# Per-group transpose-back, normalisation and output projection of the self-attention, moved into the score/probability pipeline

A Trainium2 kernel in raw Bass, reviewed for correctness before it was run.

## The reference

~~~python
import numpy as np
import jax
import jax.numpy as jnp
def _softmax(x, axis=-1):
    return jax.nn.softmax(x, axis=axis)
def _gelu(x):
    return jax.nn.gelu(x, approximate=True)
def _silu(x):
    return jax.nn.silu(x)
def _sigmoid(x):
    return jax.nn.sigmoid(x)
def _layernorm(x, axis=-1, eps=1e-05):
    m = jnp.mean(x, axis=axis, keepdims=True)
    v = jnp.var(x, axis=axis, keepdims=True)
    return (x - m) / jnp.sqrt(v + eps)
def _scatter_add(tgt, idx, src, axis=0):
    return tgt.at[idx].add(src)
def _segment_sum(src, seg, n):
    return jax.ops.segment_sum(src, seg, n)
kernel_name = 'mk_xattn_ffn_d1_seqx_r4_e53879'
def setup_inputs(seed: int=0):
    np.random.seed(seed)
    _w = jnp.asarray
    def _rec_inputs():
        import jax
        import jax.numpy as jnp
        _rk = jax.random.key(seed)
        x = -0.0003929 + 0.9999 * jax.random.normal(jax.random.fold_in(_rk, 1), (4, 512, 256), jnp.float32)
        _lenS = 512 - jax.random.randint(jax.random.fold_in(_rk, 7), (4,), 0, max(1, 512 // 4) + 1, jnp.int32)
        _lenS2 = 1601 - jax.random.randint(jax.random.fold_in(_rk, 8), (4,), 0, max(1, 1601 // 4) + 1, jnp.int32)
        _ctx_1024P = jax.random.normal(jax.random.fold_in(_rk, 11), (4, 16, 256), jnp.float32)
        _ctx_1024c = jax.random.dirichlet(jax.random.fold_in(_rk, 511), 0.3 * jnp.ones((16,), jnp.float32), (4, 1601))
        _ctx_1024t = jnp.einsum('bsk,bkd->bsd', _ctx_1024c, _ctx_1024P)
        _ctx_1024t = _ctx_1024t * jax.lax.rsqrt(jnp.mean(jnp.square(_ctx_1024t)) + 1e-12) * 0.953939
        ctx_1024 = 2.81802e-05 + 1.00001 * (_ctx_1024t + 0.3 * jax.random.normal(jax.random.fold_in(_rk, 611), (4, 1601, 256), jnp.float32))
        _validS = jnp.arange(512)[None, :] < _lenS[:, None]
        _validS2 = jnp.arange(1601)[None, :] < _lenS2[:, None]
        _causal = jnp.tril(jnp.ones((512, 512), dtype=bool))
        mask_S2_ik0 = jnp.where(_validS2[0], 0, 1).astype(jnp.int32)
        return (x, ctx_1024, mask_S2_ik0)
    x, ctx_1024, mask_S2_ik0 = _rec_inputs()
    def _L0_xattn_setup():
        import jax, jax.numpy as jnp
        import numpy as np
        DIM = 256
        NUM_HEADS = 8
        SCALE = (DIM // NUM_HEADS) ** (-0.5)
        key = jax.random.key(seed)
        k1, k2, k3, k4, k5, k6 = jax.random.split(key, 6)
        B, N, M, C = (8, 512, 512, DIM)
        x = jax.random.normal(k1, (B, N, C), dtype=jnp.float32)
        support = jax.random.normal(k2, (B, M, C), dtype=jnp.float32)
        attn_mask = jax.random.randint(k3, (M,), 0, 2, dtype=jnp.int32)
        qkv_w = jax.random.normal(k4, (3 * C, C), dtype=jnp.float32) * C ** (-0.5)
        proj_w = jax.random.normal(k5, (C, C), dtype=jnp.float32) * C ** (-0.5)
        proj_b = jax.random.normal(k6, (C,), dtype=jnp.float32) * 0.01
        return {'x': x, 'support': support, 'attn_mask': attn_mask, 'qkv_w': qkv_w, 'proj_w': proj_w, 'proj_b': proj_b}
    _L0_xattn_all = _L0_xattn_setup()
    _L0_xattn_in = {k: v for k, v in _L0_xattn_all.items() if k in ('qkv_w', 'proj_w', 'proj_b')}
    del _L0_xattn_all
    def _L0_ffn_setup():
        import jax, jax.numpy as jnp
        import numpy as np
        D = 256
        H = 16
        DK = D // H
        E = 8
        DFF = 4 * D
        TOPK = 2
        EPS = 1e-05
        def _layernorm(x, g, b):
            m = jnp.mean(x, axis=-1, keepdims=True)
            v = jnp.mean(jnp.square(x - m), axis=-1, keepdims=True)
            return (x - m) * jax.lax.rsqrt(v + EPS) * g + b
        key = jax.random.key(seed)
        ks = jax.random.split(key, 16)
        s_in = 1.0 / np.sqrt(D)
        s_ff = 1.0 / np.sqrt(DFF)
        return {'x': jax.random.normal(ks[0], (2, 512, D), dtype=jnp.float32), 'ln1_g': jnp.ones((D,), jnp.float32), 'ln1_b': jnp.zeros((D,), jnp.float32), 'w_qkv': jax.random.normal(ks[1], (D, 3 * D), jnp.float32) * s_in, 'b_qkv': jnp.zeros((3 * D,), jnp.float32), 'w_o': jax.random.normal(ks[2], (D, D), jnp.float32) * s_in, 'b_o': jnp.zeros((D,), jnp.float32), 'ln2_g': jnp.ones((D,), jnp.float32), 'ln2_b': jnp.zeros((D,), jnp.float32), 'gate_w': jax.random.normal(ks[3], (D, E), jnp.float32) * s_in, 'gate_b': jnp.zeros((E,), jnp.float32), 'W1': jax.random.normal(ks[4], (E, D, DFF), jnp.float32) * s_in, 'b1': jnp.zeros((E, DFF), jnp.float32), 'W2': jax.random.normal(ks[5], (E, DFF, D), jnp.float32) * s_ff, 'b2': jnp.zeros((E, D), jnp.float32)}
    _L0_ffn_all = _L0_ffn_setup()
    _L0_ffn_in = {k: v for k, v in _L0_ffn_all.items() if k in ('ln1_g', 'ln1_b', 'w_qkv', 'b_qkv', 'w_o', 'b_o', 'ln2_g', 'ln2_b', 'gate_w', 'gate_b', 'W1', 'b1', 'W2', 'b2')}
    del _L0_ffn_all
    return {'x': x, 'ctx_1024': ctx_1024, 'mask_S2_ik0': mask_S2_ik0, 'L0_xattn_qkv_w': _L0_xattn_in['qkv_w'], 'L0_xattn_proj_w': _L0_xattn_in['proj_w'], 'L0_xattn_proj_b': _L0_xattn_in['proj_b'], 'L0_ffn_ln1_g': _L0_ffn_in['ln1_g'], 'L0_ffn_ln1_b': _L0_ffn_in['ln1_b'], 'L0_ffn_w_qkv': _L0_ffn_in['w_qkv'], 'L0_ffn_b_qkv': _L0_ffn_in['b_qkv'], 'L0_ffn_w_o': _L0_ffn_in['w_o'], 'L0_ffn_b_o': _L0_ffn_in['b_o'], 'L0_ffn_ln2_g': _L0_ffn_in['ln2_g'], 'L0_ffn_ln2_b': _L0_ffn_in['ln2_b'], 'L0_ffn_gate_w': _L0_ffn_in['gate_w'], 'L0_ffn_gate_b': _L0_ffn_in['gate_b'], 'L0_ffn_W1': _L0_ffn_in['W1'], 'L0_ffn_b1': _L0_ffn_in['b1'], 'L0_ffn_W2': _L0_ffn_in['W2'], 'L0_ffn_b2': _L0_ffn_in['b2']}
def reference(x, ctx_1024, mask_S2_ik0, L0_xattn_qkv_w, L0_xattn_proj_w, L0_xattn_proj_b, L0_ffn_ln1_g, L0_ffn_ln1_b, L0_ffn_w_qkv, L0_ffn_b_qkv, L0_ffn_w_o, L0_ffn_b_o, L0_ffn_ln2_g, L0_ffn_ln2_b, L0_ffn_gate_w, L0_ffn_gate_b, L0_ffn_W1, L0_ffn_b1, L0_ffn_W2, L0_ffn_b2):
    import jax
    import jax.numpy as jnp
    def _L0_xattn_ref(x, support, attn_mask, qkv_w, proj_w, proj_b):
        import jax, jax.numpy as jnp
        import numpy as np
        DIM = 256
        NUM_HEADS = 8
        SCALE = (DIM // NUM_HEADS) ** (-0.5)
        B, N, C = x.shape
        wq, wk, wv = (qkv_w[:C], qkv_w[C:2 * C], qkv_w[2 * C:])
        q = jnp.einsum('bnc,dc->bnd', x, wq)
        k = jnp.einsum('bmc,dc->bmd', support, wk)
        v = jnp.einsum('bmc,dc->bmd', support, wv)
        attn = jnp.einsum('bnd,bmd->bnm', q, k) * SCALE
        attn = jax.nn.softmax(attn, axis=-1)
        attn = jnp.where(attn_mask[None, None, :] == 0, 0.0, attn)
        out = jnp.einsum('bnm,bmd->bnd', attn, v)
        out = jnp.swapaxes(out, 1, 2).reshape(B, N, C)
        out = jnp.einsum('bnc,dc->bnd', out, proj_w) + proj_b
        return out
    def _L0_ffn_ref(x, ln1_g, ln1_b, w_qkv, b_qkv, w_o, b_o, ln2_g, ln2_b, gate_w, gate_b, W1, b1, W2, b2):
        import jax, jax.numpy as jnp
        import numpy as np
        D = 256
        H = 16
        DK = D // H
        E = 8
        DFF = 4 * D
        TOPK = 2
        EPS = 1e-05
        def _layernorm(x, g, b):
            m = jnp.mean(x, axis=-1, keepdims=True)
            v = jnp.mean(jnp.square(x - m), axis=-1, keepdims=True)
            return (x - m) * jax.lax.rsqrt(v + EPS) * g + b
        B, S, _ = x.shape
        h = _layernorm(x, ln1_g, ln1_b)
        qkv = h @ w_qkv + b_qkv
        q, k, v = jnp.split(qkv, 3, axis=-1)
        q = q.reshape(B, S, H, DK)
        k = k.reshape(B, S, H, DK)
        v = v.reshape(B, S, H, DK)
        scores = jnp.einsum('bqhd,bkhd->bhqk', q, k) / np.sqrt(DK)
        attn = jax.nn.softmax(scores, axis=-1)
        o = jnp.einsum('bhqk,bkhd->bqhd', attn, v).reshape(B, S, D)
        x = x + o @ w_o + b_o
        h = _layernorm(x, ln2_g, ln2_b).reshape(B * S, D)
        logits = h @ gate_w + gate_b
        topv, topi = jax.lax.top_k(logits, TOPK)
        gw = jax.nn.softmax(topv, axis=-1)
        ew = jnp.sum(jax.nn.one_hot(topi, E, dtype=h.dtype) * gw[..., None], axis=1)
        hid = jax.nn.relu(jnp.einsum('td,edf->etf', h, W1) + b1[:, None, :])
        out_e = jnp.einsum('etf,efd->etd', hid, W2) + b2[:, None, :]
        moe = jnp.einsum('etd,te->td', out_e, ew)
        return x + moe.reshape(B, S, D)
    x = x + _L0_xattn_ref(_layernorm(x, axis=-1), ctx_1024, mask_S2_ik0, L0_xattn_qkv_w, L0_xattn_proj_w, L0_xattn_proj_b)
    x = x + _L0_ffn_ref(_layernorm(x, axis=-1), L0_ffn_ln1_g, L0_ffn_ln1_b, L0_ffn_w_qkv, L0_ffn_b_qkv, L0_ffn_w_o, L0_ffn_b_o, L0_ffn_ln2_g, L0_ffn_ln2_b, L0_ffn_gate_w, L0_ffn_gate_b, L0_ffn_W1, L0_ffn_b1, L0_ffn_W2, L0_ffn_b2)
    return x
_drawn_inputs = setup_inputs
def setup_inputs(seed=0):
    import zlib
    import numpy as np
    out = dict(_drawn_inputs(seed))
    spreads = {'L0_ffn_ln1_g': (1.0, 0.2),
     'L0_ffn_ln1_b': (0.0, 0.1),
     'L0_ffn_b_qkv': (0.0, 0.1),
     'L0_ffn_b_o': (0.0, 0.1),
     'L0_ffn_ln2_g': (1.0, 0.2),
     'L0_ffn_ln2_b': (0.0, 0.1),
     'L0_ffn_gate_b': (0.0, 0.1),
     'L0_ffn_b1': (0.0, 0.317),
     'L0_ffn_b2': (0.0, 0.1)}
    factors = {'L0_xattn_proj_b': 2.938}
    for name, (base, spread) in spreads.items():
        noise = np.random.default_rng([zlib.crc32(name.encode()), seed]).standard_normal(out[name].shape)
        drawn = base * np.exp(spread * noise) if base else spread * noise
        out[name] = jnp.asarray(drawn.astype(out[name].dtype))
    for name, factor in factors.items():
        out[name] = (out[name] * factor).astype(out[name].dtype)
    return out
~~~

## The kernel before

This version passed the check below.

Parts that the change does not touch are left out, as marked.

~~~python
from contextlib import ExitStack
import numpy as np
import concourse.bass as bass
from concourse import mybir
P = 128
F32 = mybir.dt.float32
F32R = mybir.dt.float32r
I32 = mybir.dt.int32
U32 = mybir.dt.uint32
ALU = mybir.AluOpType
ACT = mybir.ActivationFunctionType
AX = mybir.AxisListType.X
PASSES = ((1, 0), (0, 1), (0, 0))
def xattn_moe_kernel(nc, x, ctx_in, mask, qkv_w, proj_w, proj_b, ln1_g, ln1_b, w_qkv, b_qkv, w_o, b_o,
                     ln2_g, ln2_b, gate_w, gate_b, W1, b1, W2, b2, out):
    B, S, D = x.shape
    M = ctx_in.shape[1]
    E, _, DFF = W1.shape
    DC = D // P
    NT = S // P
    MT = -(-M // P)
    ML = M - (MT - 1) * P
    MG = -(-M // 512)
    H = 16
    DK = D // H
    HG = H // 4
    FT = DFF // P
    NB = B * NT
    XSCALE = float(D // 8) ** -0.5
    SSCALE = float(DK) ** -0.5
    EPS = 1e-5
# ... lines 32 to 37 left out
    with ExitStack() as keep:
# ... lines 39 to 42 left out
        def sb(name, shape, dt=F32, stack=keep):
            return stack.enter_context(nc.sbuf_tensor(unique(name), shape, dt))
        PS = keep.enter_context(nc.psum_tensor("banks", [P, 8, 512], F32))
# ... lines 46 to 71 left out
        x1_rows = nc.dram_tensor("x1_rows", (NB * P, D), F32).ap()
        x2_rows = nc.dram_tensor("x2_rows", (NB * P, D), F32).ap()
        BT = 2 * P
        BODY = 8
        NBLK = -(-(2 * NB * P // BT + E - 1) // BODY) * BODY
        sorted_in = nc.dram_tensor("sorted_in", ((NBLK + 2) * BT, D), F32).ap()
        sorted_out = nc.dram_tensor("sorted_out", (NBLK * BT, D), F32).ap()
        zeroed = keep.enter_context(nc.semaphore("zeroed"))
        ZR = (NBLK + 2) * BT // P
# ... lines 81 to 85 left out
        def semaphores(stack, names):
            made = {n: stack.enter_context(nc.semaphore(unique(n))) for n in names.split()}
# ... lines 88 to 219 left out
        with ExitStack() as bs:
# ... lines 221 to 249 left out
            def attention(b, more):
                with ExitStack() as st:
# ... lines 252 to 270 left out
                    with nc.Block() as block:
# ... lines 272 to 280 left out
                        def _(pool):
                            inverse_root(pool, s["stats"], s["inv"], 1)
                            for t in range(MT):
                                m = mrows(t)
                                pool.tensor_scalar(cm[0:m, 0, t, :], cn[0:m, t, :], mask01[0:m, t:t + 1], None,
                                                   ALU.mult).then_inc(s["cm_hi"], 1)
                            pool.wait_ge(s["xr_in"], 16)
                            for t in range(NT):
                                pool.tensor_tensor(xr[:, t, :], xr[:, t, :], pb_row[:, :], ALU.add).then_inc(s["xr_ready"], 1)
                        @block.tensor
                        def _(pe):
# ... lines 292 to 307 left out
                            for c in range(DC):
                                product(pe, bank(6 + c), lambda a, k: M_s[:, a, k, c * P:(c + 1) * P],
                                        lambda a, k: xnT[:, a, k, :], DC).then_inc(s["q_ps"], 1)
                            pe.wait_ge(s["q_lo"], DC)
                            pe.wait_ge(s["cT_lo"], len(groups))
                            def scores(t, g):
                                if t and g == 0:
                                    pe.wait_ge(s["p_ready"], t)
                                w = mcols(g) + mcols(g) % 2
                                ins = product(pe, PS[:, g, 0:w], lambda a, k: qT[:, a, k, t * P:(t + 1) * P],
# ... lines 318 to 320 left out
                            def turn_probs(t, g):
                                pe.wait_ge(s["p_ready"], t + 1)
                                n = t * MG + g
                                if n >= 2:
# ... lines 325 to 361 left out
                            for r in range(2):
                                pe.wait_ge(s["t_lo"], r + 1)
                                for c in range(DC):
                                    product(pe, PS[:, 2 * r + c, 0:D],
                                            lambda a, k: WvT_s[:, a, k, c * P:(c + 1) * P],
                                            lambda a, k: tT[:, a, r, k * D:(k + 1) * D], DC).then_inc(s["y_ps"], 1)
                        @block.scalar
                        def _(act):
                            def round_off(src, dst, ready, n, done):
                                act.wait_ge(ready, n)
                                act.activation(dst, src, ACT.Copy).then_inc(done, 1)
                            for n, (g, c) in enumerate(groups):
                                w = mcols(g)
# ... lines 375 to 379 left out
                            def exp(t):
                                act.wait_ge(s["s_max"], t + 1)
                                if t:
                                    act.wait_ge(s["pT_ps"], MG * t)
                                act.activation(pr[:, :], PS[:, 0:MG, :].rearrange("p g n -> p (g n)")[:, 0:M],
                                               ACT.Exp, bias=nb[:, t:t + 1], scale=XSCALE,
                                               accum_out=rs[:, t:t + 1]).then_inc(s["p_ready"], 1)
                            exp(0)
                            for t in range(NT):
# ... lines 389 to 406 left out
                        def _(dve):
# ... lines 408 to 410 left out
                            def remainder(src, hi, lo, ready, n, done):
                                dve.wait_ge(ready, n)
                                dve.tensor_tensor(lo, src, hi.bitcast(F32), ALU.subtract).then_inc(done, 1)
                            for n, (g, c) in enumerate(groups):
                                w = mcols(g)
# ... lines 416 to 422 left out
                            def row_max(t):
# ... lines 424 to 426 left out
                                dve.tensor_scalar(nb[:, t:t + 1], mx[:, t:t + 1], -XSCALE, None, ALU.mult)\
                                    .then_inc(s["s_max"], 1)
                            row_max(0)
                            for t in range(MT):
                                m = mrows(t)
                                dve.wait_ge(s["cm_hi"], t + 1)
                                dve.scalar_tensor_tensor(out=cm[0:m, 1, t, :], in0=cn[0:m, t, :],
                                                         scalar=mask01[0:m, t:t + 1],
                                                         in1=cm[0:m, 0, t, :].bitcast(F32), op0=ALU.mult,
                                                         op1=ALU.subtract).then_inc(s["cm_lo"], 1)
                            for t in range(NT):
                                for g in range(MG):
# ... lines 439 to 441 left out
                                    remainder(PS[0:m, 4 + n % 2, 0:k * P],
                                              pT[0:m, 0, 4 * g:4 * g + k, :].rearrange("p t n -> p (t n)"),
                                              pT[0:m, 1, 4 * g:4 * g + k, :].rearrange("p t n -> p (t n)"),
                                              s["pT_hi"], n + 1, s["pT_lo"])
                                dve.wait_ge(s["p_ready"], t + 1)
                                dve.reciprocal(ri[:, t:t + 1], rs[:, t:t + 1]).then_inc(s["ac_inv"], 1)
                                if t + 1 < NT:
                                    row_max(t + 1)
                                dve.wait_ge(s["ac_hi"], t + 1)
                                dve.scalar_tensor_tensor(out=ac[:, 1, t, :], in0=PS[:, 6 + t % 2, 0:D],
                                                         scalar=ri[:, t:t + 1], in1=ac[:, 0, t, :].bitcast(F32),
                                                         op0=ALU.mult, op1=ALU.subtract).then_inc(s["ac_lo"], 1)
                            for r in range(2):
                                remainder(bank(4 + r), tT[:, 0, r, :],
# ... lines 456 to 463 left out
                with ExitStack() as st:
# ... lines 465 to 468 left out
                    oT = early[:, :, :].rearrange("p a (g n) -> p (a g) n", n=S)
                    hT = sb("h_ts", [P, 2, DC, S], F32R, stack=st)
                    qk = sb("qk_t", [P, 2, 2 * DC, S], F32R, stack=st)
                    va = sb("v_ones", [P, NT, H, 32], stack=st)
                    Qs = sb("q_stack", [P, H // 2, S], F32R, stack=st)
                    Ks = sb("k_stack", [P, H // 2, S], F32R, stack=st)
                    mx = sb("s_max_rows", [P, NT, H], stack=st)
                    m2 = sb("neg_max_rows", [4, HG, 2, S], F32R, stack=st)
                    PG = 4
                    pe_ring = 6
                    pb = sb("s_probs", [P, pe_ring, 4, S], stack=st)
                    rec = sb("s_inv", [P, NT, H], stack=st)
                    on = pb[:, 0, 0:2, :].rearrange("p a (b d) -> p (a b) d", d=D)
                    x2 = pb[:, 0, 2:4, :].rearrange("p a (b d) -> p (a b) d", d=D)
                    oS = hT
                    s, every = semaphores(st, "stats inv hn_ready own hT_ps h32_ready hT_hi hT_lo qk_ps qk_hi qk_lo v_ps v_ready "
                                              "pile_ps q_piled k_piled late_piled s_ps s_max m_ps m_lo m_rows st_ps p_ready pv_done o_ps "
                                              "oT_ready on_ps on_ready oS_ps oS_hi oS_lo x2_ps x2_ready h0_ready h0b stored batch_in")
                    LAG = 30
                    UNITS = H * NT
                    def s_unit(i):
                        return i // NT, i % NT
                    def t_unit(j):
                        return j // (4 * NT), (j // 4) % NT, j % 4
                    with nc.Block() as block:
                        @block.sync
                        def _(sp):
                            sp.dma_start(x1_rows[bass.ds(b * S, S), :].rearrange("(t p) d -> p t d", p=P), x1[:, :, :])\
                                .then_inc(s["stored"], 16)
                            if more:
                                load_batch(sp, b + 1, s["batch_in"])
                            for g in range(HG):
                                sp.wait_ge(s["m_lo"], g + 1)
                                for h in range(4):
                                    row = 64 * (h % 2) + 3 * DK
                                    sp.dma_start(Qs[row:row + 2, (4 * g + h) // 2, :].bitcast(F32),
                                                 m2[h:h + 1, g, :, :].bitcast(F32))\
                                        .then_inc(s["m_rows"], 16)
                            for t in range(NT):
                                sp.wait_ge(s["x2_ready"], t + 1)
                                sp.dma_start(x2_rows[bass.ds(b * S + t * P, P), :], x2[:, t, :]).then_inc(s["stored"], 16)
                            sp.wait_ge(s["stored"], 16 * NT + 16)
                            if more:
                                sp.wait_ge(s["batch_in"], 48)
                        @block.gpsimd
                        def _(pool):
                            pool.memset(va[:, :, :, DK:32], 1.0)
                            inverse_root(pool, s["stats"], s["inv"], 2)
                            pool.wait_ge(s["h0_ready"], 1)
                            for t in range(NT):
                                pool.tensor_tensor(h0[:, t, :], h0[:, t, :], bo_row[:, :], ALU.add).then_inc(s["h0b"], 1)
                        @block.tensor
                        def _(pe):
                            def turn(src, b0, done):
                                for c in range(DC):
                                    for t in range(NT):
                                        ins = pe.transpose(PS[:, b0 + c, t * P:(t + 1) * P],
                                                           src[:, t, c * P:(c + 1) * P], ident[:, :])
                                    ins.then_inc(done, 1)
                            def project(n, b0):
                                f = n % 2 * DC + n // 2
                                product(pe, bank(b0), lambda a, k: Wqkv_s[:, a, k, f * P:(f + 1) * P],
                                        lambda a, k: hT[:, a, k, :], DC).then_inc(s["qk_ps"], 1)
                            def project_v(t):
                                product(pe, PS[:, 5 + t // 2, t % 2 * D:(t % 2 + 1) * D],
                                        lambda a, k: hT[:, a, k, t * P:(t + 1) * P],
                                        lambda a, k: Wqkv_s[:, a, k, 2 * D:3 * D], DC).then_inc(s["v_ps"], 1)
                            def pile_up(n, b0):
                                at, q_or_k = n // 2, n % 2
                                pe.wait_ge(s["qk_lo"], 2 * (at // 4) + 2)
                                for part in range(2):
                                    ins = pe.matmul(bank(b0), pile[:, q_or_k, part, at % 4, :],
                                                    qk[:, part, q_or_k * DC + at // 4, :], start=part == 0, stop=part == 1)
                                ins.then_inc(s["pile_ps"], 1)
                            pe.wait_ge(s["hn_ready"], 1)
                            turn(hn, 0, s["hT_ps"])
                            pe.wait_ge(s["hT_lo"], DC)
                            for n in range(2):
                                project(n, 2 + n)
# ... lines 548 to 553 left out
                            def pv(u):
                                g, kt = u // NT, u % NT
                                pe.wait_ge(s["p_ready"], 4 * u + 4)
                                if kt == 0 and g:
                                    pe.wait_ge(s["oT_ready"], g)
                                for h in range(4):
                                    ins = pe.matmul(PS[32 * h:32 * h + 32, 6, :], va[:, kt, 4 * g + h, :],
                                                    pb[:, u % pe_ring, h, :], start=kt == 0, stop=kt == NT - 1)
                                ins.then_inc(s["pv_done"], 1)
                            for i in range(UNITS + LAG + 8):
                                if i < UNITS:
                                    h, qt = s_unit(i)
                                    r = 64 * (h % 2)
                                    if i >= 3:
                                        pe.wait_ge(s["s_max"], i - 2)
                                    if i == UNITS // 2:
                                        pe.wait_ge(s["late_piled"], H // 2)
                                    pe.matmul(bank(i % 3), Qs[r:r + 3 * DK, h // 2, qt * P:(qt + 1) * P],
                                              Ks[r:r + 3 * DK, h // 2, :], start=True, stop=True).then_inc(s["s_ps"], 1)
                                if i in (0, 2):
                                    project(2 + i // 2, 3 + i // 2)
                                if i in (4, 5, 6, 7):
                                    project_v(i - 4)
                                if 8 <= i < 8 + H // 2:
                                    n = i - 8
                                    if n >= 2:
                                        pe.wait_ge(s["late_piled"], n - 1)
                                    pile_up(H // 2 + n, 3 + n % 2)
                                if i % 16 == 2 and 1 <= i // 16 <= HG:
                                    g = i // 16 - 1
                                    pe.wait_ge(s["s_max"], 16 * (g + 1))
                                    if g:
                                        pe.wait_ge(s["m_lo"], g)
                                    for qt in range(NT):
                                        ins = pe.transpose(PS[0:4, 7, qt * P:(qt + 1) * P], mx[:, qt, 4 * g:4 * g + 4],
                                                           ident[:, :])
                                    ins.then_inc(s["m_ps"], 1)
                                j = i - LAG
                                if 0 <= j < UNITS:
                                    g, kt, hh = t_unit(j)
                                    h = 4 * g + hh
                                    r = 64 * (h % 2)
                                    if j == 0:
                                        pe.wait_ge(s["late_piled"], H // 2)
                                        pe.wait_ge(s["v_ready"], NT)
                                    if j % 16 == 0:
                                        pe.wait_ge(s["m_rows"], 64 * (g + 1))
                                    if j >= 3:
                                        pe.wait_ge(s["p_ready"], j - 2)
                                    pe.matmul(bank(3 + j % 3), Ks[r:r + 3 * DK + 2, h // 2, kt * P:(kt + 1) * P],
                                              Qs[r:r + 3 * DK + 2, h // 2, :], start=True, stop=True).then_inc(s["st_ps"], 1)
                                u = (j - 6) // 4
                                if j >= 6 and (j - 6) % 4 == 0 and u < UNITS // 4 and u % PG == PG - 1:
                                    for n in range(u - PG + 1, u + 1):
                                        pv(n)
                            pe.wait_ge(s["oT_ready"], HG)
                            for t in range(NT):
                                for g in range(HG):
                                    ins = pe.transpose(PS[:, t, g * P:(g + 1) * P], oT[:, g, t * P:(t + 1) * P], ident[:, :])
                                ins.then_inc(s["on_ps"], 1)
                            pe.wait_ge(s["on_ready"], NT)
                            turn(on, 4, s["oS_ps"])
                            pe.wait_ge(s["oS_lo"], DC)
                            for t in range(NT):
                                product(pe, PS[:, t, 0:D], lambda a, k: oS[:, a, k, t * P:(t + 1) * P],
                                        lambda a, k: Wo_s[:, a, k, :], DC).then_inc(s["x2_ps"], 1)
                        @block.scalar
                        def _(act):
                            for c in range(DC):
                                act.wait_ge(s["hT_ps"], c + 1)
                                act.activation(h32[:, c, :], bank(c), ACT.Identity, bias=cols[:, 1, c:c + 1],
                                               scale=cols[:, 0, c:c + 1]).then_inc(s["h32_ready"], 1)
                                act.wait_ge(s["h32_ready"], c + 1)
                                act.activation(hT[:, 0, c, :], h32[:, c, :], ACT.Copy).then_inc(s["hT_hi"], 1)
                            def round_qk(n, b0):
                                act.wait_ge(s["qk_ps"], n + 1)
                                f = n % 2 * DC + n // 2
                                act.activation(qk[:, 0, f, :], bank(b0), ACT.Identity, bias=bqk_col[:, f:f + 1])\
                                    .then_inc(s["qk_hi"], 1)
                            def keep_stack(n, b0, done):
                                act.wait_ge(s["pile_ps"], n + 1)
                                if n % 2:
                                    ins = act.activation(Ks[:, n // 2, :], bank(b0), ACT.Identity, bias=ones_at[:, 0:1])
                                else:
                                    ins = act.activation(Qs[:, n // 2, :], bank(b0), ACT.Copy)
                                ins.then_inc(done, 1)
                            for n in range(2):
                                round_qk(n, 2 + n)
                            for n in range(1, H // 2, 2):
                                keep_stack(n, 4 + n % 4, s["k_piled"])
                            for n in range(2, 4):
                                round_qk(n, 1 + n)
                            for n in range(H // 2):
                                keep_stack(H // 2 + n, 3 + n % 2, s["late_piled"])
                            def keep_o(g):
                                act.wait_ge(s["pv_done"], NT * (g + 1))
                                act.activation(oT[:, g, :], bank(6), ACT.Copy).then_inc(s["oT_ready"], 1)
                            for j in range(UNITS):
                                u = j // 4
                                if j % 4 == 0 and u >= pe_ring:
                                    act.wait_ge(s["pv_done"], u - pe_ring + 1)
                                act.wait_ge(s["st_ps"], j + 1)
                                act.activation(pb[:, u % pe_ring, j % 4, :], bank(3 + j % 3), ACT.Exp, scale=SSCALE)\
                                    .then_inc(s["p_ready"], 1)
                                if j % 16 == 4 and j > 16:
                                    keep_o(j // 16 - 1)
                            keep_o(HG - 1)
                            for c in range(DC):
                                act.wait_ge(s["oS_ps"], c + 1)
                                act.activation(oS[:, 0, c, :], bank(4 + c), ACT.Copy).then_inc(s["oS_hi"], 1)
                        @block.vector
                        def _(dve):
                            own = chain(dve, s["own"])
                            layer_norm(dve, own, x1, h0, s["h0_ready"], s["stats"], s["inv"], hn, s["hn_ready"])
                            def h_lo(n, c):
                                dve.wait_ge(s["hT_hi"], n)
                                dve.tensor_tensor(hT[:, 1, c, :], h32[:, c, :], hT[:, 0, c, :].bitcast(F32), ALU.subtract)\
                                    .then_inc(s["hT_lo"], 1)
                            for c in range(DC):
                                h_lo(c + 1, c)
                            def qk_low(n, b0):
                                f = n % 2 * DC + n // 2
                                dve.wait_ge(s["qk_hi"], n + 1)
                                dve.scalar_tensor_tensor(out=qk[:, 1, f, :], in0=bank(b0), scalar=bqk_col[:, f:f + 1],
                                                         in1=qk[:, 0, f, :].bitcast(F32), op0=ALU.add,
                                                         op1=ALU.subtract).then_inc(s["qk_lo"], 1)
                            def keep_v(t):
                                dve.wait_ge(s["v_ps"], t // 2 * 2 + 2)
                                dve.tensor_tensor(va[:, t, :, 0:DK],
                                                  PS[:, 5 + t // 2, t % 2 * D:(t % 2 + 1) * D].rearrange("p (h d) -> p h d", h=H),
                                                  bv_row[:, :].rearrange("p (h d) -> p h d", h=H), ALU.add)\
                                    .then_inc(s["v_ready"], 1)
                            def round_max(g):
                                dve.wait_ge(s["m_ps"], g + 1)
                                own(dve.tensor_scalar(m2[:, g, 0, :], PS[0:4, 7, :], -1.0, None, ALU.mult))
                                dve.scalar_tensor_tensor(out=m2[:, g, 1, :], in0=PS[0:4, 7, :], scalar=-1.0,
                                                         in1=m2[:, g, 0, :].bitcast(F32), op0=ALU.mult,
                                                         op1=ALU.subtract).then_inc(s["m_lo"], 1)
                            for n in range(2):
                                qk_low(n, 2 + n)
                            for n in range(0, H // 2, 2):
                                dve.wait_ge(s["pile_ps"], n + 1)
                                dve.tensor_copy(Qs[:, n // 2, :], bank(4 + n % 4)).then_inc(s["q_piled"], 1)
                            for i in range(UNITS):
                                h, qt = s_unit(i)
                                dve.wait_ge(s["s_ps"], i + 1)
                                dve.tensor_reduce(mx[:, qt, h:h + 1], bank(i % 3), AX, ALU.max).then_inc(s["s_max"], 1)
                                if i in (1, 3):
                                    qk_low(2 + i // 2, 3 + i // 2)
                                if i in (6, 7, 8, 9):
                                    keep_v(i - 6)
                                if i % 16 == 3 and i > 16:
                                    round_max(i // 16 - 1)
                            round_max(HG - 1)
                            for t in range(NT):
                                o = PS[:, t, :].rearrange("p (h d) -> p h d", d=32)
                                dve.wait_ge(s["on_ps"], t + 1)
                                own(dve.reciprocal(rec[:, t, :], o[:, :, DK]))
                                dve.tensor_tensor(on[:, t, :].rearrange("p (h d) -> p h d", h=H), o[:, :, 0:DK],
                                                  rec[:, t, :].unsqueeze(2).to_broadcast([P, H, DK]), ALU.mult)\
                                    .then_inc(s["on_ready"], 1)
                            for c in range(DC):
                                dve.wait_ge(s["oS_hi"], c + 1)
                                dve.tensor_tensor(oS[:, 1, c, :], bank(4 + c), oS[:, 0, c, :].bitcast(F32), ALU.subtract)\
                                    .then_inc(s["oS_lo"], 1)
                            dve.wait_ge(s["h0b"], NT)
                            for t in range(NT):
                                dve.wait_ge(s["x2_ps"], t + 1)
                                dve.tensor_tensor(x2[:, t, :], PS[:, t, 0:D], h0[:, t, :], ALU.add).then_inc(s["x2_ready"], 1)
                    clear(every)
            with nc.Fori(0, B - 1) as b:
                attention(b, True)
            attention(B - 1, False)
        inputs.close()
        with ExitStack() as est:
            slot = sb("slot", [P, 2, NB], U32, stack=est)
            block_expert = sb("block_expert", [P, NBLK + 2], I32, stack=est)
            base = sb("base", [P, NB, D], stack=est)
            hx = sb("h_all", [P, NB, D], stack=est)
            w1r = sb("w1_raw", [P, 2, DC, DFF], stack=est)
            w2r = sb("w2_raw", [P, 2, FT, D], stack=est)
# ... lines 735 to 737 left out
            TT = BT // P
            PIECE = DC * DFF // 4
# ... lines 740 to 750 left out
            def w1_high(act, k, i, done):
                act.activation(w1_piece(w1s[:, k % 2, 0], i), w1_piece(w1r[:, k % 2], i), ACT.Copy).then_inc(done, 1)
            def w1_low(dve, k, i, ready, n, done):
                dve.wait_ge(ready, n)
                dve.tensor_tensor(w1_piece(w1s[:, k % 2, 1], i), w1_piece(w1r[:, k % 2], i),
                                  w1_piece(w1s[:, k % 2, 0], i).bitcast(F32), ALU.subtract).then_inc(done, 1)
            def w2_high(dve, k, i, done):
                dve.tensor_copy(piece(w2s[:, k % 2, 0], i, 2), piece(w2r[:, k % 2], i, 2)).then_inc(done, 1)
            def w2_low(pool, k, i, ready, n, done):
                pool.wait_ge(ready, n)
                pool.tensor_tensor(piece(w2s[:, k % 2, 1], i, 2), piece(w2r[:, k % 2], i, 2),
                                   piece(w2s[:, k % 2, 0], i, 2).bitcast(F32), ALU.subtract).then_inc(done, 1)
            with ExitStack() as st:
                x1a = [w[:, 1].rearrange("p c f -> p (c f)").rearrange("p (t d) -> p t d", d=D) for w in (w1r, w2r)]
# ... lines 765 to 790 left out
                sf = sb("slot_f", [P, 2, NB], stack=st)
                s, every = semaphores(st, "own stats inv h_ready hT_ps h32_ready hT_hi hT_lo lg_ps d_ready e_ready w_ready wT_ps "
                                          "wT_ready bias_ps x1_in x1_added expert_ready w_in0 w_in1 w1_hi w1_lo w2_hi picked_ready rank_ps num_ready slot_ready scattered")
                loaded = [st.enter_context(nc.semaphore(f"rows_in_{b}")) for b in range(B)]
# ... lines 795 to 798 left out
                with nc.Block() as block:
# ... lines 800 to 814 left out
                    def _(act):
                        for b in range(B):
                            for c in range(DC):
                                n = b * DC + c
                                act.wait_ge(s["hT_ps"], n + 1)
                                if n >= 2 * DC:
                                    act.wait_ge(s["hT_lo"], n - 2 * DC + 1)
                                act.activation(h32[:, b % 2, c, :], PS[:, n % 4, :], ACT.Identity,
                                               bias=cols[:, 3, c:c + 1], scale=cols[:, 2, c:c + 1])\
                                    .then_inc(s["h32_ready"], 1)
                                act.wait_ge(s["h32_ready"], n + 1)
                                if n >= 2 * DC:
                                    act.wait_ge(s["lg_ps"], b - 1)
                                act.activation(hT[:, b % 2, 0, c, :], h32[:, b % 2, c, :], ACT.Copy)\
                                    .then_inc(s["hT_hi"], 1)
                        act.wait_ge(s["d_ready"], 1)
                        act.activation(e2[:, :], dd[:, :], ACT.Exp).then_inc(s["e_ready"], 1)
# ... lines 832 to 839 left out
                    def _(pool):
                        for j in range(NBLK + 2):
                            ins = pool.memset(num[:, j:j + 1], float(j))
                        ins.then_inc(s["num_ready"], 1)
                        pool.wait_ge(s["stats"], 1)
                        pool.tensor_tensor(rstd[:, :], veps[:, :], halves[:, :], ALU.pow).then_inc(s["inv"], 1)
                        pool.wait_ge(s["slot_ready"], 1)
                        pool.wait_ge(zeroed, 16)
# ... lines 848 to 854 left out
                    def _(pe):
                        def turn(b):
                            pe.wait_ge(s["h_ready"], NT * (b + 1))
                            for c in range(DC):
                                n = b * DC + c
                                if n >= 4:
                                    pe.wait_ge(s["h32_ready"], n - 3)
                                for t in range(NT):
                                    ins = pe.transpose(PS[:, n % 4, t * P:(t + 1) * P],
                                                       hx[:, b * NT + t, c * P:(c + 1) * P], ident[:, :])
                                ins.then_inc(s["hT_ps"], 1)
                        turn(0)
                        for b in range(B):
                            if b + 1 < B:
                                turn(b + 1)
                            pe.wait_ge(s["hT_lo"], DC * (b + 1))
                            for t in range(NT):
                                ins = product(pe, PS[:, 6, (b * NT + t) * E:(b * NT + t + 1) * E],
# ... lines 873 to 891 left out
                    def _(dve):
# ... lines 893 to 900 left out
                        own(ins)
                        dve.tensor_scalar(veps[:, :], mv[:, :, 1], EPS, None, ALU.add).then_inc(s["stats"], 1)
                        dve.wait_ge(s["inv"], 1)
                        for t in range(NB):
                            dve.tensor_scalar(hx[:, t, :], base[:, t, :], mv[:, t, 0:1], rstd[:, t:t + 1],
                                              ALU.subtract, ALU.mult).then_inc(s["h_ready"], 1)
                        for n in range(B * DC):
                            b, c = n // DC, n % DC
                            dve.wait_ge(s["hT_hi"], n + 1)
                            dve.tensor_tensor(hT[:, b % 2, 1, c, :], h32[:, b % 2, c, :],
                                              hT[:, b % 2, 0, c, :].bitcast(F32), ALU.subtract).then_inc(s["hT_lo"], 1)
                        dve.wait_ge(s["lg_ps"], B)
                        own(dve.tensor_tensor(lg[:, :, :], PS[:, 6, 0:NB * E].rearrange("p (t e) -> p t e", e=E),
# ... lines 914 to 979 left out
            with ExitStack() as st:
# ... lines 981 to 983 left out
                RING = 3
# ... lines 985 to 1149 left out
            with ExitStack() as st:
                yg = sb("expert_rows", [P, NB, 2, D], stack=st)
                s, every = semaphores(st, "own stored out_ready")
                got = [st.enter_context(nc.semaphore(f"picked_in_{t}")) for t in range(NB)]
# ... lines 1154 to 1178 left out
_INS = ['x', 'ctx_1024', 'mask_S2_ik0', 'L0_xattn_qkv_w', 'L0_xattn_proj_w', 'L0_xattn_proj_b', 'L0_ffn_ln1_g',
        'L0_ffn_ln1_b', 'L0_ffn_w_qkv', 'L0_ffn_b_qkv', 'L0_ffn_w_o', 'L0_ffn_b_o', 'L0_ffn_ln2_g', 'L0_ffn_ln2_b',
        'L0_ffn_gate_w', 'L0_ffn_gate_b', 'L0_ffn_W1', 'L0_ffn_b1', 'L0_ffn_W2', 'L0_ffn_b2']
def kernel(**inputs):
# ... lines 1183 to 1188 left out
    for name in _INS:
        a = _np.ascontiguousarray(inputs[name])
        arrays[f"in_{name}_dram"] = a
        args.append(nc.dram_tensor(f"in_{name}_dram", a.shape, _mybir.dt.from_np(a.dtype), kind="ExternalInput").ap())
    args.append(nc.dram_tensor("out_0_dram", (4, 512, 256), _mybir.dt.float32, kind="ExternalOutput").ap())
# ... lines 1194 to 1197 left out
~~~

## The change

The tail of the self-attention block used to wait for all four head groups before transposing, dividing by the row sums, transposing again and projecting with Wo. The new version transposes each head group as soon as its output leaves PSUM, normalises it on the Vector engine, and transposes and splits the first 128-column chunk while the probabilities of the later heads are still running. The projection is accumulated chunk by chunk in banks 2 to 5. The normalised output moves into the `x1` buffer, which is free once its store to DRAM has completed.

~~~diff
--- before.py
+++ after.py
@@ -477,25 +477,27 @@
                     PG = 4
                     pe_ring = 6
                     pb = sb("s_probs", [P, pe_ring, 4, S], stack=st)
                     rec = sb("s_inv", [P, NT, H], stack=st)
-                    on = pb[:, 0, 0:2, :].rearrange("p a (b d) -> p (a b) d", d=D)
+                    on = x1
                     x2 = pb[:, 0, 2:4, :].rearrange("p a (b d) -> p (a b) d", d=D)
                     oS = hT
-                    s, every = semaphores(st, "stats inv hn_ready own hT_ps h32_ready hT_hi hT_lo qk_ps qk_hi qk_lo v_ps v_ready "
+                    s, every = semaphores(st, "x1_stored stats inv hn_ready own hT_ps h32_ready hT_hi hT_lo qk_ps qk_hi qk_lo v_ps v_ready "
                                               "pile_ps q_piled k_piled late_piled s_ps s_max m_ps m_lo m_rows st_ps p_ready pv_done o_ps "
                                               "oT_ready on_ps on_ready oS_ps oS_hi oS_lo x2_ps x2_ready h0_ready h0b stored batch_in")
                     LAG = 30
                     UNITS = H * NT
+                    OUT_AT = (UNITS + 3, UNITS + 5, UNITS + 21)
+                    CHUNK_AT = UNITS + 12
                     def s_unit(i):
                         return i // NT, i % NT
                     def t_unit(j):
                         return j // (4 * NT), (j // 4) % NT, j % 4
                     with nc.Block() as block:
                         @block.sync
                         def _(sp):
                             sp.dma_start(x1_rows[bass.ds(b * S, S), :].rearrange("(t p) d -> p t d", p=P), x1[:, :, :])\
-                                .then_inc(s["stored"], 16)
+                                .then_inc(s["x1_stored"], 16)
                             if more:
                                 load_batch(sp, b + 1, s["batch_in"])
                             for g in range(HG):
                                 sp.wait_ge(s["m_lo"], g + 1)
@@ -506,9 +508,9 @@
                                         .then_inc(s["m_rows"], 16)
                             for t in range(NT):
                                 sp.wait_ge(s["x2_ready"], t + 1)
                                 sp.dma_start(x2_rows[bass.ds(b * S + t * P, P), :], x2[:, t, :]).then_inc(s["stored"], 16)
-                            sp.wait_ge(s["stored"], 16 * NT + 16)
+                            sp.wait_ge(s["stored"], 16 * NT)
                             if more:
                                 sp.wait_ge(s["batch_in"], 48)
                         @block.gpsimd
                         def _(pool):
@@ -524,8 +526,22 @@
                                     for t in range(NT):
                                         ins = pe.transpose(PS[:, b0 + c, t * P:(t + 1) * P],
                                                            src[:, t, c * P:(c + 1) * P], ident[:, :])
                                     ins.then_inc(done, 1)
+                            def turn_out(g):
+                                pe.wait_ge(s["oT_ready"], g + 1)
+                                if g == 0:
+                                    pe.wait_ge(s["s_max"], UNITS)
+                                if g == 3:
+                                    pe.wait_ge(s["on_ready"], 1)
+                                for t in range(NT):
+                                    ins = pe.transpose(PS[:, g % 3, t * P:(t + 1) * P], oT[:, g, t * P:(t + 1) * P], ident[:, :])
+                                ins.then_inc(s["on_ps"], 1)
+                            def turn_chunk(c, b0):
+                                pe.wait_ge(s["on_ready"], 2 * c + 2)
+                                for t in range(NT):
+                                    ins = pe.transpose(PS[:, b0, t * P:(t + 1) * P], on[:, t, c * P:(c + 1) * P], ident[:, :])
+                                ins.then_inc(s["oS_ps"], 1)
                             def project(n, b0):
                                 f = n % 2 * DC + n // 2
                                 product(pe, bank(b0), lambda a, k: Wqkv_s[:, a, k, f * P:(f + 1) * P],
                                         lambda a, k: hT[:, a, k, :], DC).then_inc(s["qk_ps"], 1)
@@ -578,8 +594,13 @@
                                     n = i - 8
                                     if n >= 2:
                                         pe.wait_ge(s["late_piled"], n - 1)
                                     pile_up(H // 2 + n, 3 + n % 2)
+                                if i in OUT_AT:
+                                    turn_out(OUT_AT.index(i))
+                                if i == CHUNK_AT:
+                                    pe.wait_ge(s["m_lo"], HG)
+                                    turn_chunk(0, 7)
                                 if i % 16 == 2 and 1 <= i // 16 <= HG:
                                     g = i // 16 - 1
                                     pe.wait_ge(s["s_max"], 16 * (g + 1))
                                     if g:
@@ -605,19 +626,21 @@
                                 u = (j - 6) // 4
                                 if j >= 6 and (j - 6) % 4 == 0 and u < UNITS // 4 and u % PG == PG - 1:
                                     for n in range(u - PG + 1, u + 1):
                                         pv(n)
-                            pe.wait_ge(s["oT_ready"], HG)
-                            for t in range(NT):
-                                for g in range(HG):
-                                    ins = pe.transpose(PS[:, t, g * P:(g + 1) * P], oT[:, g, t * P:(t + 1) * P], ident[:, :])
-                                ins.then_inc(s["on_ps"], 1)
-                            pe.wait_ge(s["on_ready"], NT)
-                            turn(on, 4, s["oS_ps"])
-                            pe.wait_ge(s["oS_lo"], DC)
-                            for t in range(NT):
-                                product(pe, PS[:, t, 0:D], lambda a, k: oS[:, a, k, t * P:(t + 1) * P],
-                                        lambda a, k: Wo_s[:, a, k, :], DC).then_inc(s["x2_ps"], 1)
+                            turn_out(HG - 1)
+                            pe.wait_ge(s["oS_lo"], 1)
+                            pe.wait_ge(s["on_ready"], 3)
+                            pe.wait_ge(s["p_ready"], UNITS)
+                            for c in range(DC):
+                                if c:
+                                    turn_chunk(1, 1)
+                                    pe.wait_ge(s["oS_lo"], 2)
+                                for t in range(NT):
+                                    ins = product(pe, PS[:, 2 + t, 0:D], lambda a, k: oS[:, a, c, t * P:(t + 1) * P],
+                                                  lambda a, k: Wo_s[:, a, c, :], 1, first=c == 0, last=c == DC - 1)
+                                    if c:
+                                        ins.then_inc(s["x2_ps"], 1)
                         @block.scalar
                         def _(act):
                             for c in range(DC):
                                 act.wait_ge(s["hT_ps"], c + 1)
@@ -644,8 +667,11 @@
                             for n in range(2, 4):
                                 round_qk(n, 1 + n)
                             for n in range(H // 2):
                                 keep_stack(H // 2 + n, 3 + n % 2, s["late_piled"])
+                            def round_out(c, b0):
+                                act.wait_ge(s["oS_ps"], c + 1)
+                                act.activation(oS[:, 0, c, :], bank(b0), ACT.Copy).then_inc(s["oS_hi"], 1)
                             def keep_o(g):
                                 act.wait_ge(s["pv_done"], NT * (g + 1))
                                 act.activation(oT[:, g, :], bank(6), ACT.Copy).then_inc(s["oT_ready"], 1)
                             for j in range(UNITS):
@@ -656,12 +682,12 @@
                                 act.activation(pb[:, u % pe_ring, j % 4, :], bank(3 + j % 3), ACT.Exp, scale=SSCALE)\
                                     .then_inc(s["p_ready"], 1)
                                 if j % 16 == 4 and j > 16:
                                     keep_o(j // 16 - 1)
+                                if j == CHUNK_AT - LAG + 4:
+                                    round_out(0, 7)
                             keep_o(HG - 1)
-                            for c in range(DC):
-                                act.wait_ge(s["oS_ps"], c + 1)
-                                act.activation(oS[:, 0, c, :], bank(4 + c), ACT.Copy).then_inc(s["oS_hi"], 1)
+                            round_out(1, 1)
                         @block.vector
                         def _(dve):
                             own = chain(dve, s["own"])
                             layer_norm(dve, own, x1, h0, s["h0_ready"], s["stats"], s["inv"], hn, s["hn_ready"])
@@ -704,23 +730,27 @@
                                     keep_v(i - 6)
                                 if i % 16 == 3 and i > 16:
                                     round_max(i // 16 - 1)
                             round_max(HG - 1)
-                            for t in range(NT):
-                                o = PS[:, t, :].rearrange("p (h d) -> p h d", d=32)
-                                dve.wait_ge(s["on_ps"], t + 1)
-                                own(dve.reciprocal(rec[:, t, :], o[:, :, DK]))
-                                dve.tensor_tensor(on[:, t, :].rearrange("p (h d) -> p h d", h=H), o[:, :, 0:DK],
-                                                  rec[:, t, :].unsqueeze(2).to_broadcast([P, H, DK]), ALU.mult)\
+                            for g in range(HG):
+                                o = PS[:, g % 3, :].rearrange("p (t h d) -> p t h d", h=4, d=32)
+                                inv = rec[:, :, 4 * g:4 * g + 4]
+                                dve.wait_ge(s["on_ps"], g + 1)
+                                if g == 0:
+                                    dve.wait_ge(s["x1_stored"], 16)
+                                own(dve.reciprocal(inv, o[:, :, :, DK]))
+                                dve.tensor_tensor(on[:, :, :].rearrange("p t (h d) -> p t h d", h=H)[:, :, 4 * g:4 * g + 4, :],
+                                                  o[:, :, :, 0:DK], inv.unsqueeze(3).to_broadcast([P, NT, 4, DK]), ALU.mult)\
                                     .then_inc(s["on_ready"], 1)
-                            for c in range(DC):
-                                dve.wait_ge(s["oS_hi"], c + 1)
-                                dve.tensor_tensor(oS[:, 1, c, :], bank(4 + c), oS[:, 0, c, :].bitcast(F32), ALU.subtract)\
-                                    .then_inc(s["oS_lo"], 1)
+                                if g % 2:
+                                    c = g // 2
+                                    dve.wait_ge(s["oS_hi"], c + 1)
+                                    dve.tensor_tensor(oS[:, 1, c, :], bank((7, 1)[c]), oS[:, 0, c, :].bitcast(F32),
+                                                      ALU.subtract).then_inc(s["oS_lo"], 1)
                             dve.wait_ge(s["h0b"], NT)
                             for t in range(NT):
                                 dve.wait_ge(s["x2_ps"], t + 1)
-                                dve.tensor_tensor(x2[:, t, :], PS[:, t, 0:D], h0[:, t, :], ALU.add).then_inc(s["x2_ready"], 1)
+                                dve.tensor_tensor(x2[:, t, :], PS[:, 2 + t, 0:D], h0[:, t, :], ALU.add).then_inc(s["x2_ready"], 1)
                     clear(every)
             with nc.Fori(0, B - 1) as b:
                 attention(b, True)
             attention(B - 1, False)
~~~

## The check

The check is the build for the chip, then a run in the instruction-level simulator with its race detector on. The run must end, and the outputs must be finite and agree with the reference within bounds. The ways it can end:

A. it passes
B. a data race: two accesses to the same memory (SBUF, PSUM or DRAM) that nothing orders, a PSUM bank conflict among them
C. a semaphore race: a wait that different increments can meet, or an increment or clear that is not ordered with a wait and can change what the wait sees
D. deadlock or hang: instructions wait on each other for ever, whether the build finds the cycle, the simulator stops, or the run times out
E. NaN or inf turns up in an output or on the way
F. wrong values: finite, but they differ from the reference by more than the check allows
G. a read of memory that was never written or still holds another tile's data, or an access out of bounds
H. the build refuses the kernel: no space, an operand or instruction that the hardware rules do not allow, or a check of the builder such as low-precision accumulation
I. the chip stops the program with an error

## The review, before the run

Sizes: NT=4, DC=2, HG=4, UNITS=64, LAG=30. So `OUT_AT` is (67, 69, 85), `CHUNK_AT` is 76, and ACT runs `round_out(0, 7)` at j=50.

**`x1` reused as `on` (highest risk).** The `x1_rows` store reads it by DMA and `layer_norm` reads it on DVE. The first overwrite is the g=0 multiply, behind `dve.wait_ge(s["x1_stored"], 16)`. That semaphore has one DMA and one wait, so 16 means the whole transfer. The `layer_norm` reads precede `hT_lo`, on which DVE's later waits depend. The next batch's write to `x1` lies in another Block. An alias of `x1` written during this block would already have raced in the passing version.

**`stored`.** It now counts only four x2 stores, and `16 * NT` = 64 matches. `x1_stored` is in `every`; DVE waits on it before the block ends, so the clear follows.

**Banks 0–2.**
- The last score reads are units 63, 61 and 62. `turn_out(0)` waits for `s_max` at 64, which covers all three banks.
- `turn_out(3)` reuses bank 0 after `on_ready` reaches 1, posted by the multiply that follows the chained reciprocal.
- `turn_chunk(1, 1)` reuses bank 1 after `on_ready` reaches 4.

**Bank 7.** `turn_chunk(0, 7)` waits for `m_lo` at 4, which follows both reads in `round_max(3)`. ACT reads the bank after `oS_ps`, and DVE reads it after `oS_hi`, so the two reads are ordered.

**Banks 2–5 for the projection.** Bank 2 is released by `on_ready` 3, and banks 3–5 by `p_ready` 64. Each bank holds one open accumulation group; the transposes between the two chunks go to bank 1, so no start flag clears another group's bits. The zero region is one bank, as the Trainium skill's PSUM page states.

**Deadlock.**
- `oT_ready` 1 comes at ACT j=20 (PE i=50), before i=67.
- `oT_ready` 2 comes at j=36, needing st at i=66 and pv u=7 at i=64, before i=69.
- At i=76 PE needs `on_ready` 2, which needs only `on_ps` 2 (i=69), `m_ps` 4 (i=66) and the store.
- DVE then waits for `oS_hi` 1 at ACT j=50, which needs st at i=80. PE between 76 and 80 needs only `m_rows` 256 and `p_ready`, neither behind that DVE wait.
- `oT_ready` 3 comes at j=52, needing st at i=82 and pv u=11 at i=80, before i=85.
- In the tail, `oT_ready` 4, `on_ps` 4, `on_ready` 4, `oS_ps` 2, `oS_hi` 2, `oS_lo` 2 and `x2_ps` form a chain without a cycle.

**Counts.** `on_ps` 4, `on_ready` 4, `oS_ps`, `oS_hi` and `oS_lo` 2 each, `x2_ps` 4. Each is raised by one engine only.

**Layout.** pv places head h of the group on partitions 32h to 32h+31. After the transpose a row reads t·128 + 32h + d, matching `"p (t h d) -> p t h d", h=4, d=32`. Column 16 holds the sum. Groups 0 and 1 fill columns 0–127, matching `2 * c + 2`. The multiply has at most three free dimensions; the broadcast operand uses steps 16, 1, 0.

**`oS` over `hT`.** The projections reading `hT` end by i=7, far behind the `st_ps` values ACT has waited for. Writing chunk 1 does not touch chunk 0 while PE reads it.

**`x2` in `pb` slot 0.** It is written after `x2_ps`, which follows pv(12) in PE order.

**Numerics.** The same three passes run over both chunks. All of `oT` is written, since `va` fills 32 columns per head.

**Least trust.** `product(..., 1, first=c == 0, last=c == DC - 1)` uses keywords whose definition is not shown. The change leaves the helper untouched, so it presumably supports them already. The hidden definition of `x1` comes second.

Chances: A 89%, B 4%, C 1%, D 2%, E 0.5%, F 1.5%, G 0.5%, H 1%, I 0.5%.

Forecast: A

## The result

The version passed the check.

## Which parts matter

Each of these was run through the same check:

- the change without its part at lines 582 to 619 (from `if i % 16 == 2 and 1 <= i // 16 <= HG:`) of the kernel before: deadlocked ("DeadlockException: Deadlock detected! / simulate(): machine quiescent with 27 timeline(s) still parked — deadlock: /   core 0 I-1052: parked on SemWait { wait: SyncWait { sync_type: semaphore, id: 179, ant_name: Some("x2_ready"), wait_mode: sem_ge_imm, wait_value: Some(1), wait_reg: None }, receive_overhead_ns: 0 }")
- the change without its part at lines 708 to 722 (from `for t in range(NT):`) of the kernel before: failed with a data race ("RaceCondition: Single-core race (core 0) / WRITE(x1) without proper synchronization with prior op READ(x1) that updates x1_stored to 16, but this WRITE only waited on x1_stored >= 0. The prior op is SDMA packets on HWDGE queue of SP (qSPDynamicHW) engines 0,1,2,3,4,5,6,7,8,9,10,11,12,13,14,15 (#10 on engine 0). / Prior Instruction I-1013 :  SP DMACopy out=[dt.float32@x1_rows_set:R[SP_tmp_1011][[256, 128], [32768, 4], [1, 256]], R64[SP_bcreg1_lo:SP_bcreg1_hi]] in=[dt.float32@x1_set:[[1024, 128], [256, 4], [1, 256]], R64[SP_bcreg1_lo:SP_bcreg1_hi]] queue=q")

## Why

It holds because each buffer or bank reused earlier than before stands behind a wait that orders the reuse, and each new PE step sits late enough in the trip order. Two runs decide parts of this. The rest is counting.

**`x1` as `on`.** The store `sp.dma_start(x1_rows[...], x1[:, :, :])` reads `x1` while the attention runs. DVE's first multiply overwrites it behind `dve.wait_ge(s["x1_stored"], 16)`. One DMA feeds that semaphore, so 16 means the whole transfer. With the old DVE loop left in, which has no such wait, the run failed: "WRITE(x1) without proper synchronization with prior op READ(x1) that updates x1_stored to 16". The wait is therefore needed. The x2 stores raise `stored` too, but SP issues them only after DVE's `x2_ready`, so they could not have met a wait for 16 there; the separate semaphore keeps the two counts apart.

**PE and ACT must move together.** With the old PE code left in, the run deadlocked. In code order, ACT's `round_out(0, 7)` stands inside its loop at j=50. PE's old `turn(on, 4, s["oS_ps"])` stands after its whole loop. ACT waits for `oS_ps` 1 with 51 exponentials posted. By count, PE stops at i=84, j=54, on `p_ready` 52, before reaching the transposes. The printed message names only the end of the chain, a wait for `x2_ready` 1.

**Trip positions.** The third `turn_out` waits for `oT_ready` 3, which ACT posts after exp j=52. That needs the `st_ps` matmul of i=82, which follows `turn_out` within a trip, so 83 is the earliest workable place and 85 leaves two trips. Position 82 would hang (not run). The second needs j=36 from i=66, so 67 is its earliest place and 69 is used. For the first, `pe.wait_ge(s["s_max"], UNITS)` is met by scores issued up to i=63, before 67. `CHUNK_AT` 76 precedes i=80, where PE issues the matmul for ACT's j=50.

**Banks.** Groups 0 to 2 land in banks 0 to 2 only after all score reads. Group 3 reuses bank 0 after `pe.wait_ge(s["on_ready"], 1)`. Bank 7 is free after `pe.wait_ge(s["m_lo"], HG)`. The projection uses banks 2 to 5 behind `on_ready` 3 and `p_ready` 64. Between its two chunks the transposes write bank 1, outside those four accumulation groups. The four transposes of a chunk fill all 512 columns of their bank, so sent to one of banks 2 to 5 there they would spoil the first chunk's sums in columns 0 to 255 (not run).

**`pb` slot 0.** Probabilities of u=12 return to it (12 % 6 = 0). Leaving the early `on` there would collide with them (not run). `x2` may stay in slot 0 because `x2_ps` follows `pv(12)` in PE order.

**Layout.** Transposed columns are t·128 + 32h + d, as `"p (t h d) -> p t h d"` with h=4, d=32 reads them. The row sum is at d=16. Chunk c needs groups 2c and 2c+1, which is `on_ready` 2c+2.

**Not settled.** The runs do not test the bank waits one by one or the margins of the trip positions. The bodies of `product` and `layer_norm` and the definition of `x1` are not printed; the pass shows only that they work together with the change.

## On a chip

No chip run is shown, and the simulator pass gives no measured gain from the earlier transposes. The Trainium skill's page "ScalarE: Activation LUTs" gives `exp` a measured error of up to 165 ULP for inputs in [1,2).

## The review in hindsight

The forecast was right. The deciding steps were two: finding the wait that orders each reuse of a buffer or bank, and placing each PE wait by trip against the ACT step that meets it, for example "`oT_ready` 3 comes at j=52, needing st at i=82 and pv u=11 at i=80, before i=85".

The two runs support the places it chose. The `x1` reuse it ranked first does race without the `x1_stored` wait. Its deadlock trace between i=76 and i=80 concerns the same hand-off that hangs when PE keeps its old code.

It named `product(..., first=..., last=...)` as the least trusted place; the pass closes that. The next batch's write to `x1` was closed only by "lies in another Block", which the printed lines do not show in full.

It did not say why `on` had to leave `pb`, although u=12 returning to slot 0 is countable from `u % pe_ring`. That would have been a useful check that the move was necessary.

## What to carry to other kernels

When a late step is moved into a pipelined loop, write down for each new wait the trip that posts it and the trip that waits, including the order inside one trip, and move every engine's side together. The run with the old PE part deadlocked for lack of this.
When a buffer is reused as soon as its DMA store ends, give that store its own semaphore and make the overwriting engine itself wait for the full 16. Without the DVE wait the run reported a race on `x1`.
When an accumulation is split in time, check that nothing else writes its columns or starts a group in the same bank and partition quadrant between its parts.
